# A change to a kernel

A Trainium2 kernel in raw Bass. Each change is traced through the code before it is run; then its result is given, and at the end why.

## The inputs

The reference program's inputs, by name, type and shape:

~~~text
x: float32 [32, 128, 128]
cond_1024: float32 [32, 128]
L0_cond_W_z: float32 [128, 128]
L0_cond_U_z: float32 [128, 128]
L0_cond_C_z: float32 [128, 128]
L0_cond_b_z: float32 [128]
L0_cond_W_r: float32 [128, 128]
L0_cond_U_r: float32 [128, 128]
L0_cond_C_r: float32 [128, 128]
L0_cond_b_r: float32 [128]
L0_cond_W: float32 [128, 128]
L0_cond_U: float32 [128, 128]
L0_cond_C: float32 [128, 128]
L0_cond_b: float32 [128]
L0_attn_W_in: float32 [128, 648]
L0_attn_conv_w: float32 [384, 16]
L0_attn_conv_b: float32 [384]
L0_attn_dt_bias: float32 [8]
L0_attn_A_log: float32 [8]
L0_attn_D: float32 [8]
L0_attn_init_states: float32 [8, 32, 64]
L0_attn_norm_w: float32 [256]
L0_attn_W_out: float32 [256, 128]
L0_attn_W_nl: float32 [128, 128]
L0_attn_b_nl: float32 [128]
L0_cond2_WQ_w: float32 [128, 1024]
L0_cond2_WQ_b: float32 [1024]
L0_cond2_WK_w: float32 [128, 1024]
L0_cond2_WK_b: float32 [1024]
L0_cond2_WV_w: float32 [128, 1024]
L0_cond2_WV_b: float32 [1024]
L0_cond2_WO_w: float32 [1024, 128]
L0_cond2_WO_b: float32 [128]
L0_ffn_router_kernel_DE: float32 [128, 8]
L0_ffn_kernel_gating_EDF: float32 [8, 128, 256]
L0_ffn_kernel_up_EDF: float32 [8, 128, 256]
L0_ffn_kernel_down_EFD: float32 [8, 256, 128]
L1_cond_Wx: float32 [128, 512]
L1_cond_Wh: float32 [128, 512]
L1_cond_b: float32 [512]
L1_attn_wq: float32 [128, 128]
L1_attn_bq: float32 [128]
L1_attn_wk: float32 [128, 128]
L1_attn_bk: float32 [128]
L1_attn_wv: float32 [128, 128]
L1_attn_bv: float32 [128]
L1_attn_wo: float32 [128, 128]
L1_attn_bo: float32 [128]
L1_attn_rel_bias: float32 [32, 16]
L1_cond2_Wx: float32 [128, 512]
L1_cond2_Wh: float32 [128, 512]
L1_cond2_b: float32 [512]
L1_ffn_sw1: float32 [128, 256]
L1_ffn_sw2: float32 [128, 256]
L1_ffn_sw3: float32 [256, 128]
L1_ffn_ew1: float32 [8, 128, 256]
L1_ffn_ew2: float32 [8, 128, 256]
L1_ffn_ew3: float32 [8, 256, 128]
L1_ffn_rw: float32 [128, 8]
L1_ffn_rb: float32 [8]
~~~

## The kernel

This version passes the check below. Parts that the changes do not touch are left out, as marked.

~~~python
import concourse.bass as bass
from concourse import mybir
from contextlib import ExitStack
from itertools import chain
import struct
F32 = mybir.dt.float32
F32R = mybir.dt.float32r
BF16 = mybir.dt.bfloat16
ALU = mybir.AluOpType
ACT = mybir.ActivationFunctionType
AX = mybir.AxisListType
NB, T, D = 32, 128, 128
# ... lines 13 to 21 left out
    def inc(self, name, *key, by=1):
        self.value[name] = self.value.get(name, 0) + by
        if self.counting:
            self.place[(name, *key)] = self.value[name]
        return self.sem(name), by
    def dma(self, name, *key):
        return self.inc(name, *key, by=16)
    def at(self, name, *key):
        if self.counting:
            return self.sem(name), 1
        return self.sem(name), self.place[(name, *key)]
# ... lines 33 to 40 left out
def weave(*lanes):
    lanes = [x if isinstance(x, tuple) else (x, 1) for x in lanes]
    while lanes:
        for lane in list(lanes):
            for _ in range(lane[1]):
                try:
                    next(lane[0])
# ... lines 48 to 50 left out
def bc(ap, axis, n):
    a = ap.unsqueeze(axis)
    shape = list(a.shape)
    shape[axis] = n
    return a.broadcast_to(shape)
def mm(e, out, lhsT, rhs, start, stop):
    return e.matmul(out, lhsT, rhs, start=start, stop=stop, skip_group_check=True)
# ... lines 58 to 61 left out
def mmh(e, out, o, w, h):
    for j in range(0, 128, 32):
        last = mm(e, out[j:j + 32, o:o + 32], w[:, j:j + 32], h, False, True)
    return last
def act(e, out, in_, func, bias=0.0, scale=1.0):
    return e.activation(out, in_, func, bias=bias, scale=scale)
def stt(e, out, a, s, b, op0, op1):
    return e.scalar_tensor_tensor(out=out, in0=a, scalar=s, in1=b, op0=op0, op1=op1)
def ts(e, out, a, s1, op0, s2=None, op1=None):
    if op1 is None:
        return e.tensor_scalar(out, a, s1, None, op0)
    return e.tensor_scalar(out, a, s1, s2, op0, op1)
def red(e, out, a, op):
    return e.tensor_reduce(out, a, axis=AX.X, op=op)
# ... lines 76 to 107 left out
class Kernel:
    def __init__(self, nc, ctx, I, out):
        self.nc, self.ctx, self.I, self.out = nc, ctx, I, out
        self.sig = Signals(nc, ctx)
        self.at, self.inc, self.dma = self.sig.at, self.sig.inc, self.sig.dma
        sb = self.sb
        self.X = sb("X", [128, NB, T])
        self.G = sb("G", [128, NB, T])
        self.bank = [ctx.enter_context(nc.psum_tensor(f"B{i}", [128, 512], F32)) for i in range(8)]
# ... lines 117 to 119 left out
        with nc.sbuf_tensor("work", [128, 74 * 256], F32) as self.work:
            pass
# ... lines 122 to 131 left out
    def sb(self, name, shape, dt=F32):
        return self.ctx.enter_context(self.nc.sbuf_tensor(name, shape, dt))
# ... lines 134 to 138 left out
        t, at = base
# ... lines 140 to 149 left out
    def then(self, e, instruction, name, *key):
        instruction.then_inc(*self.inc(name, *key))
        e.wait_ge(*self.at(name, *key))
    def tensor(self, e):
        self.load_pe(e)
        weave(self.gru_pe(e), self.mprep_pe(e))
        weave((self.mdt_pe(e), 2), chain(self.mamba_pe(e, 0), self.cprep_pe(e)), self.mamba_pe(e, 1), self.conv_pe(e))
# ... lines 157 to 160 left out
    def scalar(self, e):
        self.load_act(e)
        weave(self.gru_act(e), self.mprep_act(e))
        weave((self.mdt_act(e), 2), chain(self.mamba_act(e, 0), self.cprep_act(e)), self.mamba_act(e, 1), self.conv_act(e))
# ... lines 165 to 169 left out
    def vector(self, e):
        self.load_dve(e)
        weave(self.gru_dve(e), self.mprep_dve(e))
        weave((self.mdt_dve(e), 2), chain(self.mamba_dve(e, 0), self.cprep_dve(e)), self.mamba_dve(e, 1), self.conv_dve(e))
# ... lines 174 to 193 left out
    def lay_constants(self):
        sb = self.sb
        self.ident = sb("ident", [128, 128])
        self.identb = sb("identb", [128, 128], BF16)
# ... lines 198 to 209 left out
    def constants_pool(self, e):
        at, inc, then = self.at, self.inc, self.then
        then(e, e.memset(self.ident[:], 0.0), "const", "zero")
        then(e, sel(e, self.ident[:], self.ident[:], ALU.not_equal, 1.0, 0, [[-1, 128]], 1), "const", "ident")
        e.tensor_copy(self.identb[:], self.ident[:]).then_inc(*inc("const", "identb"))
        then(e, e.memset(self.ones[:], 1.0), "const", "ones")
        sel(e, self.tri[:], self.ones[:], ALU.is_ge, 0.0, 0, [[1, 128]], -1).then_inc(*inc("const", "tri"))
        sel(e, self.low[:], self.ones[:], ALU.is_gt, 0.0, 0, [[-1, 128]], 1).then_inc(*inc("const", "low"))
        e.wait_ge(*at("const", "tri"))
        ts(e, self.triq[:], self.tri[:], 0.25, ALU.mult).then_inc(*inc("const", "triq"))
    def late_constants_pool(self, e):
        inc, then = self.inc, self.then
        then(e, sel(e, self.blk[:], self.ones[:, 0:2], ALU.is_ge, 0.0, 0, [[-64, 2]], 1), "const", "blk0")
        sel(e, self.blk[:], self.blk[:], ALU.is_ge, 0.0, 63, [[64, 2]], -1).then_inc(*inc("const", "blk"))
        yield
        then(e, e.memset(self.selc[:], 0.0), "const", "selc0")
        for part in range(3):
            yield
            then(e, sel(e, self.selc[:], self.selc[:], ALU.not_equal, 1.0, -16 * part, [[-1, 16], [0, 64]], 1),
                 "const", "selc", part)
        yield
        then(e, e.memset(self.h3[:], 0.5), "const", "h30")
        sel(e, self.h3[:], self.h3[:], ALU.not_equal, 1.0, -2, [[0, 1]], 1).then_inc(*inc("const", "h3"))
        for x in range(8):
            yield
            e.memset(self.rev[:, x:x + 1], float(8 - x)).then_inc(*inc("const", "rev"))
        for part in self.lind_pool(e):
            yield
    def load_sp(self, e):
        I, dma = self.I, self.dma
        e.dma_start(self.cond[:], I["cond_1024"]).then_inc(*dma("ld.cond"))
        for i, n in enumerate(GATES):
            e.dma_start(self.gw[:, i, :], I[n]).then_inc(*dma("ld.gates"))
        for i, n in enumerate(("L0_cond_b_z", "L0_cond_b_r", "L0_cond_b")):
            e.dma_start(self.gb[:, i:i + 1], col(I[n])).then_inc(*dma("ld.gates"))
# ... lines 245 to 248 left out
    def load_x(self, e, u):
        src = self.I["x"][u * 8:u * 8 + 8].rearrange("b t d -> t b d")
        e.dma_start(self.xt[:, u * 8:u * 8 + 8, :], src).then_inc(*self.dma(f"ld.x{u}"))
    def load_pe(self, e):
        at, inc = self.at, self.inc
        e.wait_ge(*at("ld.cond"))
        e.wait_ge(*at("const", "ident"))
        e.transpose(self.bank[0][:, 0:32], self.cond[:], self.ident[0:32, 0:32]).then_inc(*inc("condt"))
        for u in range(8):
            B = self.bank[2 + u % 4]
            if u % 2 == 0:
                e.wait_ge(*at(f"ld.x{u // 2}"))
            if u >= 4:
                e.wait_ge(*at(("xin.act", "xin.dve")[u % 2], u - 4))
            for j in range(4):
                last = e.transpose(B[:, j * 128:(j + 1) * 128], self.xt[:, 4 * u + j, :], self.ident[:])
            last.then_inc(*inc("xt", u))
    def load_act(self, e):
        at, inc = self.at, self.inc
        self.load_x(e, 0)
        self.load_x(e, 2)
        e.wait_ge(*at("condt"))
        act(e, self.condT[:], self.bank[0][:, 0:32], ACT.Copy).then_inc(*inc("condT", 1))
        act(e, self.condT2[:], self.bank[0][:, 0:32], ACT.Copy, scale=2.0).then_inc(*inc("condT", 2))
        for u in range(0, 8, 2):
            e.wait_ge(*at("xt", u))
            act(e, flat(self.X, UNITS[u]), self.bank[2 + u % 4][:], ACT.Copy).then_inc(*inc("xin.act", u))
    def load_dve(self, e):
        at, inc = self.at, self.inc
        for u in range(1, 8, 2):
            e.wait_ge(*at("xt", u))
            e.tensor_copy(flat(self.X, UNITS[u]), self.bank[2 + u % 4][:]).then_inc(*inc("xin.dve", u))
    def lay_gru(self):
        sb = self.sb
        self.gw = sb("gw", [128, 9, 128])
# ... lines 284 to 314 stand in the diff
        e.wait_ge(*at("gru.w", "w"))
        e.wait_ge(*at("condT", 2))
        for g in range(3):
            last = mm(e, self.bank[6][:, g * 32:g * 32 + 32], gw[:, 6 + g, :], self.condT[:], True, True)
        last.then_inc(*inc("gru.cond"))
# ... lines 320 to 340 stand in the diff
        for g in range(3):
# ... lines 342 to 383 stand in the diff
    def lay_mamba(self):
        sb = self.sb
        self.win = sb("win", [128, 648])
        self.wout = sb("wout", [128, 2, 128])
        self.wnl = sb("wnl", [128, 128])
        self.bnl = sb("bnl", [128, 1])
        self.nw = sb("nw", [128, 2])
        self.cw = sb("cw", [128, 3, 16])
        self.cb = sb("cb", [128, 3])
        self.dtb = sb("dtb", [128, 8])
        self.alog = sb("alog", [128, 8])
        self.dcol = sb("dcol", [128, 2])
        self.dg = sb("dg", [128, 2, 128])
        self.h0 = sb("h0", [128, 2, 64])
        self.h0T = sb("h0T", [64, 256])
        self.tap = self.area([self.work, 74 * 256 - 3 * NT * 128], [128, 3 * NT, 128])
        w = [self.work, 0]
        ar = lambda *s, dt=F32: self.area(w, list(s), dt)
        self.cvb = [ar(128, 3, 512) for _ in range(4)]
        self.c0b = [ar(128, 512) for _ in range(3)]
        self.XP = [ar(128, 4, 144) for _ in range(3)]
# ... lines 405 to 410 left out
            m = {"E": [self.area(wc, [128, 8, 128]) for _ in range(2)], "z": [self.area(wc, [128, 256]) for _ in range(2)]}
            m |= {"xdt": ar(128, 256), "cbm": ar(128, 128), "y4": ar(128, 4, 256), "sq": self.area(c, [128, 256]),
                  "ss": ar(128, 4), "yT": ar(128, 2, 512), "tm": ar(128, 512)}
            self.mw.append(m)
    def mprep_load(self, e):
        I = self.I
        pairs = [(self.win[:], I["L0_attn_W_in"]),
                 (self.wout[:], I["L0_attn_W_out"].rearrange("(c p) n -> p c n", p=128)),
                 (self.wnl[:], I["L0_attn_W_nl"]),
                 (self.bnl[:], col(I["L0_attn_b_nl"])),
                 (self.cw[:], I["L0_attn_conv_w"].rearrange("(c p) k -> p c k", p=128)),
                 (self.dtb[:], bc(I["L0_attn_dt_bias"], 0, 128)),
                 (self.alog[:], bc(I["L0_attn_A_log"], 0, 128)),
                 (self.h0[:], I["L0_attn_init_states"].rearrange("(c h) q n -> (h q) c n", c=2))]
        for c in range(2):
            pairs.append((self.nw[:, c:c + 1], col(I["L0_attn_norm_w"][c * 128:c * 128 + 128])))
            for j in range(4):
                pairs.append((self.dcol[32 * j:32 * j + 32, c:c + 1],
                              bc(I["L0_attn_D"][4 * c + j:4 * c + j + 1], 0, 32)))
        for c in range(3):
            pairs.append((self.cb[:, c:c + 1], col(I["L0_attn_conv_b"][c * 128:c * 128 + 128])))
# ... lines 432 to 438 stand in the diff
            last = e.transpose(self.bank[1][0:64, c * 128:c * 128 + 128], self.h0[:, c, :], self.ident[:])
        last.then_inc(*self.inc("mprep.h0"))
# ... lines 441 to 449 stand in the diff
            yield
        e.wait_ge(*at("ld.mamba"))
        for c in range(2):
            ts(e, self.wout[:, c, :], self.wout[:, c, :], self.nw[:, c:c + 1], ALU.mult)
        self.then(e, ts(e, self.dcol[:], self.dcol[:], 0.5, ALU.mult), "mprep.dve", "D")
        e.wait_ge(*at("const", "ident"))
        for c in range(2):
            ts(e, self.dg[:, c, :], self.ident[:], self.dcol[:, c:c + 1], ALU.mult)
        for c in range(3):
            for k in range(NT):
                if c + k == 0:
                    e.wait_ge(*at("xt", 7))
                ts(e, self.tap[:, c * NT + k, :], self.ident[:], self.cw[:, c, k:k + 1], ALU.mult)
                if k % 2:
                    yield
        e.wait_ge(*at("mprep.act", "A"))
        ts(e, self.alog[:], self.alog[:], -1.0, ALU.mult).then_inc(*inc("mprep.dve", "A"))
    def mdt_pe(self, e):
# ... lines 468 to 474 stand in the diff
        last.then_inc(*self.inc("mdt.pe", "x"))
        for _ in range(12):
            yield
        e.wait_ge(*at("mdt.dve", "a"))
        e.wait_ge(*at("const", "tri"))
        P2 = B[:, 256:512].rearrange("p (b h) -> p b h", h=8)
        mm(e, P2, self.tri[:], self.adt, True, True).then_inc(*self.inc("mdt.pe", "c"))
    def mdt_act(self, e):
        at = self.at
        e.wait_ge(*at("mdt.dve", "e"))
        act(e, self.q1, self.q1, ACT.Exp).then_inc(*self.inc("mdt.act", "e"))
        for _ in range(12):
            yield
        e.wait_ge(*at("mdt.pe", "c"))
        P2 = self.bank[0][:, 256:512].rearrange("p (b h) -> p b h", h=8)
        act(e, self.ec, P2, ACT.Exp).then_inc(*self.inc("mdt.act", "c"))
    def mdt_dve(self, e):
        at, then = self.at, self.then
        P = self.bank[0][:, 0:256].rearrange("p (b h) -> p b h", h=8)
        x, ex, z, q, a = self.dth, self.q1, self.q2, self.q3, self.adt
        e.wait_ge(*at("mdt.pe", "x"))
        then(e, e.tensor_tensor(x, P, bc(self.dtb[:], 1, NB), ALU.add), "mdt.dve", "x")
        stt(e, ex, x, -1.0, x, ALU.mult, ALU.min).then_inc(*self.inc("mdt.dve", "e"))
        yield
        e.wait_ge(*at("mdt.act", "e"))
        then(e, ts(e, z, ex, 2.0, ALU.add), "mdt.dve", "z2")
# ... lines 501 to 504 left out
        then(e, ts(e, q, ex, 1 / 19, ALU.mult, 1 / 17, ALU.add), "mdt.dve", "q")
        for k in (15, 13, 11, 9, 7, 5, 3, 1):
            then(e, e.tensor_tensor(q, q, ex, ALU.mult), "mdt.dve", "qm", k)
            then(e, ts(e, q, q, 1.0 / k, ALU.add), "mdt.dve", "qa", k)
            yield
        e.tensor_tensor(q, q, z, ALU.mult)
        then(e, ts(e, x, x, 0.0, ALU.max, 0.5, ALU.mult), "mdt.dve", "xp")
        then(e, e.tensor_tensor(x, x, q, ALU.add), "mdt.dve", "dt")
        yield
        then(e, e.tensor_tensor(a, x, bc(self.alog[:], 1, NB), ALU.mult), "mdt.dve", "ah")
        ts(e, a, a, 2.0, ALU.mult).then_inc(*self.inc("mdt.dve", "a"))
        yield
    def conv_pe(self, e):
        at, inc = self.at, self.inc
        BI, BT = self.bank[6], self.bank[7]
        e.wait_ge(*at("gru.g", T - 1))
        e.wait_ge(*at("mprep.dve", "A"))
        n = 0
        for u in range(8):
            for c in range(3):
                X = self.XP[n % 3]
                if n:
                    e.wait_ge(*at("conv.x", n - 1))
                mm(e, BI[:], self.win[:, 256 + c * 128:384 + c * 128], flat(self.G, UNITS[u]), True, True).then_inc(
# ... lines 529 to 534 left out
                for k in range(NT):
                    last = mm(e, BT[:], self.tap[:, c * NT + k, :], X[:, :, 1 + k:129 + k], k == 0, k == NT - 1)
# ... lines 537 to 542 left out
    def conv_act(self, e):
        at, inc = self.at, self.inc
# ... lines 545 to 551 left out
        def tanh(n):
# ... lines 553 to 555 left out
            act(e, self.cth[n % 2], self.cvb[n // 3 % 4][:, n % 3, :], ACT.Tanh, scale=0.5).then_inc(*inc("conv.th", n))
# ... lines 557 to 576 left out
        for _ in range(4):
            yield
        tanh(n - 1)
    def conv_dve(self, e):
        at, inc = self.at, self.inc
        def silu(n):
            u, c, th = n // 3, n % 3, self.cth[n % 2]
            cv, C0 = self.cvb[u % 4], self.c0b[u % 3]
            e.wait_ge(*at("conv.th", n))
            if c < 2:
                stt(e, cv[:, c, :], th, 1.0, cv[:, c, :], ALU.add, ALU.mult).then_inc(*inc("conv.silu", n))
            else:
                if u >= 3:
                    e.wait_ge(*at(f"mw{(u - 3) % 2}.pe", "y", (u - 3) // 2 * 4 + 3))
                stt(e, C0[0:64, :], th[64:128, :], 1.0, cv[64:128, c, :], ALU.add, ALU.mult).then_inc(*inc("conv.silu", "C"))
                stt(e, cv[0:64, c, :], th[0:64, :], 1.0, cv[0:64, c, :], ALU.add, ALU.mult).then_inc(*inc("conv.silu", n))
        for _ in range(4):
            yield
        n = 0
        for u in range(8):
            for c in range(3):
                X, acc = self.XP[n % 3], self.cvb[u % 4][:, c, :].rearrange("p (b t) -> p b t", b=4)
# ... lines 599 to 602 left out
                for k in range(NT, 16):
                    if k > NT:
                        e.wait_ge(*at("conv.acc", n, k - 1))
                    stt(e, acc, X[:, :, 1 + k:129 + k], self.cw[:, c, k:k + 1], acc, ALU.mult, ALU.add).then_inc(
# ... lines 607 to 620 left out
        for _ in range(MAMBA_UNIT_TURNS[wk][i]):
            yield
    def mamba_pe(self, e, wk):
        at, inc = self.at, self.inc
        m, pe, dve, a = self.mw[wk], f"mw{wk}.pe", f"mw{wk}.dve", f"mw{wk}.act"
        B0, B1, B2 = self.bank[3 * wk:3 * wk + 3]
        def sums(n):
# ... lines 628 to 631 left out
            if n > 4 and n % 4 == 1:
                e.wait_ge(*at(dve, "X", n // 4 - 1))
# ... lines 634 to 637 left out
        def gate(n):
            e.wait_ge(*at(a, "ex", n, 0))
            mm(e, B1[:, 0:256], self.G[:, UNITS[wk + 2 * (n // 4)][n % 4], :], self.win[:, 0:256], True, True).then_inc(
                *inc(pe, "z", n))
        def cross(n):
# ... lines 643 to 648 left out
            for c in range(2):
                last = e.transpose(B2[:, c * 128:c * 128 + 128], cv[:, c, t_], self.ident[:])
            last.then_inc(*inc(pe, "bc", n))
        for _ in range(MAMBA_DT_TURNS):
            yield
        e.wait_ge(*at("const", "low"))
# ... lines 655 to 661 left out
        for i in range(4):
# ... lines 663 to 697 left out
            for h in range(2):
# ... lines 699 to 705 left out
                for j in (2 * h, 2 * h + 1):
                    for c in range(2):
                        last = e.transpose(B2[:, j % 2 * 256 + c * 128:j % 2 * 256 + c * 128 + 128],
                                           m["y4"][:, j, c * 128:c * 128 + 128], self.ident[:])
# ... lines 710 to 723 left out
    def mamba_act(self, e, wk):
        at, inc = self.at, self.inc
# ... lines 726 to 734 left out
        def exps(n):
            ef = m["E"][n % 2].rearrange("p h t -> p (h t)")
            for i, B in enumerate((B1, B2)):
                e.wait_ge(*at(pe, "lo", n, i))
                act(e, ef[:, 512 * i:512 * i + 512], B[:], ACT.Exp).then_inc(*inc(me, "ex", n, i))
        def gate(n):
# ... lines 741 to 743 left out
            act(e, m["z"][n % 2], B1[:, 0:256], ACT.Tanh, scale=0.5).then_inc(*inc(me, "z", n))
# ... lines 745 to 752 left out
        for _ in range(MAMBA_DT_TURNS):
            yield
        e.wait_ge(*at("mdt.dve", "a"))
        e.wait_ge(*at("const", "tri"))
# ... lines 757 to 764 left out
        for i in range(4):
# ... lines 766 to 801 left out
            act(e, m["tm"][:], m["tm"][:], ACT.Sqrt).then_inc(*inc(me, "ts", i))
            for _ in range(3):
                yield
    def mamba_dve(self, e, wk):
        at, inc, then = self.at, self.inc, self.then
        m, pe, me, a = self.mw[wk], f"mw{wk}.pe", f"mw{wk}.dve", f"mw{wk}.act"
        B0, B1, B2 = self.bank[3 * wk:3 * wk + 3]
        def gate(n):
            z = m["z"][n % 2]
            e.wait_ge(*at(a, "z", n))
            stt(e, z, z, 1.0, B1[:, 0:256], ALU.add, ALU.mult).then_inc(*inc(me, "zz", n))
        for _ in range(MAMBA_DT_TURNS + 4):
# ... lines 814 to 816 left out
        e.wait_ge(*at("const", "triq"))
        for i in range(4):
# ... lines 819 to 823 left out
            for j in range(4):
# ... lines 825 to 828 left out
                e.wait_ge(*at(pe, "bc", n))
# ... lines 830 to 837 left out
                e.tensor_tensor(E, E, bc(m["cbm"][:], 1, 8), ALU.mult).then_inc(*inc(me, "e", n))
# ... lines 839 to 858 left out
            for j in range(4):
                ts(e, m["y4"][:, j, :], m["y4"][:, j, :], m["ss"][:, j:j + 1], ALU.mult).then_inc(*inc(me, "n", i, j))
# ... lines 861 to 868 left out
            e.wait_ge(*at(a, "ts", i))
# ... lines 870 to 872 left out
            stt(e, flat(self.X, ub), B1[:], self.bnl[:], flat(self.X, ub), ALU.add, ALU.add).then_inc(*inc(me, "X", i))
            yield
    def mamba_pool(self, e, wk):
        for i in range(4):
            ub = UNITS[wk + 2 * i]
            e.wait_ge(*self.at(f"mw{wk}.dve", "X", i))
            e.tensor_tensor(flat(self.X, ub), flat(self.X, ub), flat(self.G, ub), ALU.add).then_inc(
# ... lines 880 to 884 left out
        sb = self.sb
# ... lines 886 to 911 left out
    def cond2_biases_load(self, e):
        I = self.I
        e.dma_start(self.bo[:], col(I["L0_cond2_WO_b"])).then_inc(*self.dma("ld.cb"))
        for c in range(8):
            for d, n in ((self.ckc[:, 0, :], "L0_cond2_WQ_b"), (self.ckc[:, 1, :], "L0_cond2_WK_b"),
                         (self.bv, "L0_cond2_WV_b")):
                e.dma_start(d[:, c:c + 1], col(I[n][c * 128:c * 128 + 128])).then_inc(*self.dma("ld.cb"))
    def mamba_end(self, e):
        for wk in range(2):
            e.wait_ge(*self.at(f"mw{wk}.pool", "X", 3))
    def mamba_first_end(self, e):
        e.wait_ge(*self.at("mw0.pool", "X", 3))
        e.wait_ge(*self.at("conv.silu", 23))
    def cprep_load(self, e, queue):
        W = lambda n: self.I[n].rearrange("k (c m) -> k c m", c=8)
        self.mamba_first_end(e)
        if queue == "scalar":
            e.dma_start(self.WK, W("L0_cond2_WK_w")).then_inc(*self.dma("ld.cw1"))
            e.dma_start(self.WQ, W("L0_cond2_WQ_w")).then_inc(*self.dma("ld.cw3"))
        else:
            e.dma_start(self.WV, W("L0_cond2_WV_w")).then_inc(*self.dma("ld.cw2"))
# ... lines 933 to 946 left out
    def cprep_pe(self, e):
        at, inc, bank = self.at, self.inc, self.bank
        yield
        self.mamba_first_end(e)
        e.wait_ge(*at("ld.cw1"))
        e.wait_ge(*at("ld.cw2"))
# ... lines 953 to 956 left out
        e.wait_ge(*at("ld.cw3"))
# ... lines 958 to 964 left out
        e.wait_ge(*at("ld.cw4"))
# ... lines 966 to 986 left out
        at, inc = self.at, self.inc
# ... lines 988 to 1010 left out
        for B, x, name in ((self.bank[0], self.Gak, "Gak"), (self.bank[1], self.cak, "cak")):
# ... lines 1012 to 1014 left out
    def cprep_dve(self, e):
        at, inc = self.at, self.inc
# ... lines 1017 to 1019 left out
        e.wait_ge(*at("ld.cb"))
# ... lines 1021 to 1027 left out
        e.tensor_copy(self.bqb, bc(self.ckc[:, 0, :], 2, 128)).then_inc(*inc("cprep.dve", "bqb"))
        yield
        yield
        for i, W in enumerate((self.WQ, self.WK)):
            for h in range(2):
                d = self.wqk[i][h]
                e.wait_ge(*at("cprep.act", "w", i, h))
                e.tensor_tensor(d[1][:], W[:, 4 * h:4 * h + 4, :].rearrange("p c m -> p (c m)"), d[0][:].bitcast(F32),
                                ALU.subtract).then_inc(*inc("cprep.dve", "w", i, h))
# ... lines 1037 to 1055 left out
    def cond2_pe(self, e, wk):
        at, inc = self.at, self.inc
# ... lines 1058 to 1060 left out
        for _ in range(COND2_LAG * wk):
# ... lines 1062 to 1065 left out
        e.wait_ge(*at("const", "blk"))
        for i in range(4):
# ... lines 1068 to 1076 left out
            if i:
                e.wait_ge(*at(a, "G", i - 1))
# ... lines 1079 to 1103 left out
            e.wait_ge(*at(dve, "A", i))
# ... lines 1105 to 1140 left out
    def cond2_act(self, e, wk):
        at, inc = self.at, self.inc
# ... lines 1143 to 1145 left out
        for _ in range(COND2_LAG * wk):
            yield
        e.wait_ge(*at(f"cd{wk}.pool"))
        def split(i):
            if i:
                e.wait_ge(*at(pe, "q", i - 1, 7))
            act(e, self.gr[wk][0][:], flat(self.X, UNITS[wk + 2 * i]), ACT.Copy).then_inc(*inc(a, "x", i))
        split(0)
        for i in range(4):
# ... lines 1155 to 1172 left out
            act(e, m["sc"], m["sc"], ACT.Exp, scale=0.125).then_inc(*inc(a, "e", i))
# ... lines 1174 to 1189 left out
            act(e, flat(self.G, un), Bs[:], ACT.Identity, bias=self.bo[:]).then_inc(*inc(a, "G", i))
            yield
    def cond2_dve(self, e, wk):
        at, inc, then = self.at, self.inc, self.then
        m, pe, dve, a = self.cd[wk], f"cd{wk}.pe", f"cd{wk}.dve", f"cd{wk}.act"
        KP, pr, sc, R = m["KP"], m["pr"], m["sc"], m["R"]
        four = lambda x: x.rearrange("p (b t) -> p b t", b=4)
# ... lines 1197 to 1199 left out
        S3, R3 = Sv[:, :, 1:4, :], Rv[:, :, 1:4, :]
        for _ in range(COND2_LAG * wk):
            yield
        def split(i):
            e.wait_ge(*at(a, "x", i))
            e.tensor_tensor(self.gr[wk][1][:], flat(self.X, UNITS[wk + 2 * i]), self.gr[wk][0][:].bitcast(F32),
                            ALU.subtract).then_inc(*inc(dve, "x", i))
        split(0)
        for i in range(4):
# ... lines 1209 to 1235 left out
            e.tensor_tensor(sc, sc, bc(m["m"], 2, 4), ALU.subtract).then_inc(*inc(dve, "sm", i))
# ... lines 1237 to 1247 left out
            e.tensor_copy(Av[:, :, :, 2, :], R3).then_inc(*inc(dve, "A", i))
            yield
            yield
            for c in range(8):
                if c == 4 and i < 3:
                    split(i + 1)
                for j in range(3):
                    n = 24 + 3 * c + j
                    B = self.cond2_ring(wk, 43 * i + 19 + 3 * c + j)
# ... lines 1257 to 1263 left out
                    e.tensor_tensor(four(pr[n % 5]), four(B[:]), KP[:, c, :, j:j + 128], ALU.mult).then_inc(
# ... lines 1265 to 1267 left out
                if c in (3, 7):
# ... lines 1269 to 1271 left out
                    e.tensor_tensor(av, av, pr[(24 + 3 * c + 2) % 5], ALU.add).then_inc(*inc(dve, "att", i, c))
# ... lines 1273 to 1276 left out
    def cond2_pool(self, e, wk):
        at, inc = self.at, self.inc
# ... lines 1279 to 1286 left out
        for _ in range(COND2_LAG * wk):
            yield
        for i in range(4):
            for _ in range(29):
                yield
            for c in range(8):
# ... lines 1293 to 1303 left out
                e.tensor_tensor(av, u0, u1, ALU.add).then_inc(*inc(f"cd{wk}.pool", i, c))
                if c not in (3, 7):
                    e.wait_ge(*at(f"cd{wk}.pool", i, c))
                    e.wait_ge(*at(dve, "v", i, c, 2))
                    e.tensor_tensor(av, av, u2, ALU.add).then_inc(*inc(f"cd{wk}.pool", "att", i, c))
# ... lines 1309 to 1313 left out
        sb = self.sb
# ... lines 1315 to 1322 left out
        self.hh = [ar(128, 512) for _ in range(4)]
# ... lines 1324 to 1334 left out
        sb = self.sb
# ... lines 1336 to 1343 left out
    def lind_pool(self, e):
        then = self.then
        e.memset(self.b3[:], 0.0).then_inc(*self.inc("const", "b3"))
# ... lines 1347 to 1367 left out
    def cond2_end(self, e):
        for wk in range(2):
            e.wait_ge(*self.at(f"cd{wk}.act", "G", 3))
    def weight_load(self, e, li, x):
        I = self.I
# ... lines 1373 to 1376 left out
        for dst, src in ((w[:, 0:256], g), (w[:, 256:512], u),
                         (w[:, 512:768].rearrange("p (c d) -> p c d", c=2), d.rearrange("(c f) d -> f c d", c=2))):
            e.dma_start(dst, src).then_inc(*self.dma(f"ld.we{x}", li))
    def lstm_load(self, e, li):
        I, n = self.I, ("L1_cond", "L1_cond2")[li]
        wx, wh = (I[n + x].rearrange("k (g e) -> k g e", g=4) for x in ("_Wx", "_Wh"))
        b = I[n + "_b"].rearrange("(g e) -> g e", g=4)
        for to, of in ((slice(0, 2), slice(0, 2)), (slice(2, 3), slice(3, 4)), (slice(3, 4), slice(2, 3))):
            e.dma_start(self.lw[:, to, :], wx[:, of, :]).then_inc(*self.dma("ld.lstm", li))
            e.dma_start(self.lw[:, 4 + to.start:4 + to.stop, :], wh[:, of, :]).then_inc(*self.dma("ld.lstm", li))
            e.dma_start(self.b4[to, :], b[of]).then_inc(*self.dma("ld.lstm", li))
    def mix_early_sp(self, e, li):
        I = self.I
        e.dma_start(self.rw[li][:], I[("L0_ffn_router_kernel_DE", "L1_ffn_rw")[li]]).then_inc(*self.dma("ld.rw", li))
        if li:
            e.dma_start(self.rb[:], bc(I["L1_ffn_rb"], 0, 128)).then_inc(*self.dma("ld.rb"))
            e.wait_ge(*self.at("l.dve", "h", 0, T - 1))
        self.lstm_load(e, li)
    def mix_sp(self, e, li):
        at, dma, E = self.at, self.dma, 8 + li
# ... lines 1397 to 1402 left out
        def gate(u, x):
# ... lines 1404 to 1407 left out
            e.dma_start(self.Wb[n % 4], bc(self.wdr[u % 2][x], 0, 128)).then_inc(*dma(f"wb{n % 4}", li, n))
# ... lines 1409 to 1433 left out
    def lstm_prep_pool(self, e, li):
        inc, lw = self.inc, self.lw
        e.wait_ge(*self.at("ld.lstm", li))
# ... lines 1437 to 1442 left out
    def lstm_prep_dve(self, e, li):
        at, inc, then = self.at, self.inc, self.then
        b3, b4, r4, q4 = self.b3, self.b4, self.r4, self.q4
        e.wait_ge(*at("ld.lstm", li))
        e.wait_ge(*at("const", "h3"))
        e.wait_ge(*at("const", "b3"))
# ... lines 1449 to 1457 left out
    def lstm_inputs_pe(self, e, li, q):
        B, BO = self.lstm_banks(q)
        B3, B1 = (x.rearrange("p (s g b) -> p s g b", s=4, b=32) for x in (B[:, 0:384], BO[:, 0:128]))
        xq = self.X[:, :, 4 * q:4 * q + 4].rearrange("p b s -> p s b")
# ... lines 1462 to 1470 left out
    def lstm_step_pe(self, e, li, t, strips):
        at, inc = self.at, self.inc
        if t == 0:
# ... lines 1474 to 1479 left out
            hp = self.condT2[:]
        else:
            e.wait_ge(*at("l.dve", "h", li, t - 1))
            hp = self.G[:, :, t - 1]
        B, BO = self.lstm_banks(t // 4)
# ... lines 1485 to 1495 left out
    def lstm_gates_act(self, e, li, t):
        B, BO = self.lstm_banks(t // 4)
        e.wait_ge(*self.at("l.pe", "z", li, t))
        act(e, self.lth[:, 0:96], B[:, t % 4 * 96:t % 4 * 96 + 96], ACT.Tanh).then_inc(*self.inc("l.act", "a", li, t))
        e.wait_ge(*self.at("l.pe", "o", li, t))
        act(e, self.lth[:, 128:160], BO[:, t % 4 * 32:t % 4 * 32 + 32], ACT.Tanh).then_inc(*self.inc("l.act", "o", li, t))
    def lstm_cell_act(self, e, li, t):
        e.wait_ge(*self.at("l.dve", "D", li, t))
        act(e, self.ltc[:], self.lth[:, 96:128], ACT.Tanh, scale=0.5).then_inc(*self.inc("l.act", "c", li, t))
    def lstm_step_dve(self, e, li, t):
        at, inc, th, pq = self.at, self.inc, self.lth, self.lpq
# ... lines 1507 to 1510 left out
        stt(e, th[:, 96:128], pq[:, 32:64], 0.5, pq[:, 0:32], ALU.mult, ALU.add).then_inc(*inc("l.dve", "D", li, t))
        e.wait_ge(*at("l.act", "c", li, t))
        stt(e, self.G[:, :, t], th[:, 128:160], 1.0, self.ltc[:], ALU.add, ALU.mult).then_inc(*inc("l.dve", "h", li, t))
# ... lines 1514 to 1532 left out
    def route_exp_act(self, e, li, u, x):
        e.wait_ge(*self.at("m.dve", ("sub", "q")[x], li, u))
        r = self.rt[("pr", "q1")[x]]
        act(e, r, r, ACT.Exp).then_inc(*self.inc("m.act", "ex", li, u, x))
# ... lines 1537 to 1541 left out
    def route_max_dve(self, e, li, u):
        at, inc, then, R = self.at, self.inc, self.then, self.rt
        n, pr, m1 = "m.dve", R["pr"], R["m1"]
        P = self.bank[7][:, 0:32].rearrange("p (i x) -> p i x", x=8)
        e.wait_ge(*at("m.pe", "lg", li, u))
        if li:
            e.wait_ge(*at("ld.rb"))
# ... lines 1549 to 1552 left out
        e.tensor_tensor(pr, pr, bc(m1, 2, 8), ALU.subtract).then_inc(*inc(n, "sub", li, u))
    def route_top_dve(self, e, li, u):
        at, inc, then, R = self.at, self.inc, self.then, self.rt
# ... lines 1556 to 1565 left out
        e.wait_ge(*at("const", "rev"))
# ... lines 1567 to 1582 left out
        if li:
            e.tensor_tensor(q1, m1, m2, ALU.add).then_inc(*inc(n, "q", li, u))
        else:
            e.tensor_tensor(q1, m2, m1, ALU.subtract).then_inc(*inc(n, "q", li, u))
        yield
    def route_weight_dve(self, e, li, u):
        at, inc, then, R = self.at, self.inc, self.then, self.rt
# ... lines 1590 to 1608 left out
        e.tensor_tensor(f1, f1, f2, ALU.add).then_inc(*inc(n, "W", li, u))
        yield
    def unit_split_act(self, e, li, u):
# ... lines 1612 to 1615 left out
        act(e, self.tokens(self.gr[u % 2][0][:]), self.chunk(self.G, u), ACT.Copy).then_inc(*self.inc("m.act", "gr", li, u))
    def unit_split_dve(self, e, li, u):
        d = self.gr[u % 2]
        e.wait_ge(*self.at("m.act", "gr", li, u))
        e.tensor_tensor(self.tokens(d[1][:]), self.chunk(self.G, u), self.tokens(d[0][:].bitcast(F32)), ALU.subtract).then_inc(
            *self.inc("m.dve", "gr", li, u))
    def weight_hi_act(self, e, li, x, c=slice(0, 768)):
        e.wait_ge(*self.at(f"ld.we{x}", li))
# ... lines 1624 to 1626 left out
    def mix_pe(self, e, li):
        at, inc, E = self.at, self.inc, 8 + li
        BG, BU, BO = self.bank[2], self.bank[3], self.bank[6]
        self.bank7_free = None
        if li == 0:
            self.cond2_end(e)
            e.wait_ge(*at("ld.rw", 0))
# ... lines 1634 to 1636 left out
        for beat, k, t in self.beats(li):
# ... lines 1638 to 1644 left out
            if k is not None:
# ... lines 1646 to 1654 left out
                mm3(e, BG[:], [p[:, fc * 128:fc * 128 + 128] for p in w], b, True, True).then_inc(*inc("m.pe", "G", li, k))
                if k:
                    e.wait_ge(*at("m.dve", "hh", li, k - 1))
# ... lines 1658 to 1676 left out
        for _ in prep:
            pass
    def mix_act(self, e, li):
        at, inc, E = self.at, self.inc, 8 + li
# ... lines 1681 to 1689 left out
        for beat, k, t in self.beats(li):
# ... lines 1691 to 1704 left out
            if 0 <= j < 16 * E:
                e.wait_ge(*at("m.dve", "hh", li, j))
                if j >= 4:
                    e.wait_ge(*at("m.pe", "d", li, j - 4))
                act(e, self.hr[j % 4][0][:], self.hh[j % 4], ACT.Copy).then_inc(*inc("m.act", "h", li, j))
            if t is not None:
                self.lstm_cell_act(e, li, t)
            if k is not None:
                e.wait_ge(*at("m.pe", "G", li, k))
                if k >= 2:
                    e.wait_ge(*at("m.dve", "pu" if self.unit_of(li, k - 2)[1] < 8 else "hh", li, k - 2))
# ... lines 1716 to 1731 left out
        for _ in prep:
            pass
    def mix_dve(self, e, li):
        at, inc, E = self.at, self.inc, 8 + li
        BU, BO = self.bank[3], self.bank[6]
# ... lines 1737 to 1748 left out
        for beat, k, t in self.beats(li):
# ... lines 1750 to 1756 left out
            if 0 <= j < 16 * E:
                hr = self.hr[j % 4]
                e.wait_ge(*at("m.act", "h", li, j))
                e.tensor_tensor(hr[1][:], self.hh[j % 4], hr[0][:].bitcast(F32), ALU.subtract).then_inc(*inc("m.dve", "h", li, j))
            if k is not None:
# ... lines 1762 to 1773 left out
                h.then_inc(*inc("m.dve", "hh", li, k))
# ... lines 1775 to 1779 left out
            if d % (2 * E) == 2 * E - 1 and 0 <= u < 8:
# ... lines 1781 to 1784 left out
                e.tensor_tensor(self.tokens(self.ot) if li else Xu, Xu, O, ALU.add).then_inc(*inc("m.dve", "x", li, u))
# ... lines 1786 to 1801 left out
        for _ in prep:
# ... lines 1803 to 1841 left out
    def aprep_load(self, e):
        I = self.I
        for dst, src in ([(self.araw[:, i, :], I["L1_attn_w" + c]) for i, c in enumerate("qkvo")] +
# ... lines 1845 to 1848 left out
            e.dma_start(dst, src).then_inc(*self.dma("ld.attn"))
    def aprep_pe(self, e):
        at, inc, B = self.at, self.inc, self.bank[7]
        e.wait_ge(*at("ld.attn"))
# ... lines 1853 to 1858 left out
        mm(e, B[:, 0:1], self.awT[3], self.abv, True, True).then_inc(*inc("aprep.pe", "bv"))
# ... lines 1860 to 1870 left out
    def aprep_act(self, e):
        at, inc, B = self.at, self.inc, self.bank[7]
# ... lines 1873 to 1878 left out
        for g in range(8):
# ... lines 1880 to 1882 left out
            act(e, d, B[:].rearrange("p (q h) -> p q h", h=16), ACT.Copy).then_inc(*inc("aprep.act", "b", g))
            yield
    def aprep_dve(self, e):
        at, inc, then, rel, relb = self.at, self.inc, self.then, self.rel, self.relb
        e.wait_ge(*at("ld.attn"))
# ... lines 1888 to 1899 left out
        e.tensor_tensor(self.ab[:, 3:4], self.ab[:, 3:4], self.bank[7][:, 0:1], ALU.add).then_inc(*inc("aprep.dve", "bo"))
        yield
    def attn_begin(self, e):
        e.wait_ge(*self.at("l.dve", "h", 0, T - 1))
# ... lines 1904 to 1909 left out
    def attn_pe(self, e):
        at, inc, bank = self.at, self.inc, self.bank
        B1, B2, BV, M0, M1 = bank[0:2], bank[2:4], bank[4:6], bank[6], bank[7]
        Mb = M1[:].bitcast(BF16)
        for s, n2, n1, pair in self.attn_slots():
# ... lines 1915 to 1934 left out
            if n1 is not None:
# ... lines 1936 to 1940 left out
                B = B1[n1 % 2]
# ... lines 1942 to 1962 left out
            if 0 <= n < 128:
                u, x = n // 8, n % 8
                i, g = x // 4, x % 4
                B = BV[u % 2]
# ... lines 1967 to 1982 left out
    def attn_act(self, e):
        at, inc = self.at, self.inc
        B2, M0, M1 = self.bank[2:4], self.bank[6], self.bank[7]
        for s, n2, n1, pair in self.attn_slots():
# ... lines 1987 to 1998 left out
            if n2 is not None:
                e.wait_ge(*at("at.dve", "b", n2))
                p = self.aP[n2 % 4].rearrange("p h q -> p (h q)")
                act(e, p, p, ACT.Exp).then_inc(*inc("at.act", "e", n2))
# ... lines 2003 to 2024 left out
    def attn_dve(self, e):
        at, inc, then = self.at, self.inc, self.then
        B1, B2, BV, nm = self.bank[0:2], self.bank[2:4], self.bank[4:6], self.anm
        self.attn_begin(e)
        for s, n2, n1, pair in self.attn_slots():
            if n2 is not None:
# ... lines 2031 to 2034 left out
                e.tensor_tensor(self.aP[n2 % 4].rearrange("p h q -> p (h q)"), B2[n2 % 2][:],
                                self.bT[:, 4 * g:4 * g + 4, :].rearrange("p h q -> p (h q)"), ALU.add).then_inc(
# ... lines 2037 to 2047 left out
            if u is not None:
                B = BV[u % 2]
# ... lines 2050 to 2053 left out
                e.tensor_tensor(self.aO, B[:, 0:256], self.arc, ALU.mult).then_inc(*inc("at.dve", "o", u))
            u = pair(-A_OUT - 1)
            if u is not None:
                Xu = flat(self.X, PAIRS[u])
                e.wait_ge(*at("at.pe", "wo", u))
                stt(e, Xu, BV[u % 2][:, 0:256], self.ab[:, 3:4], Xu, ALU.add, ALU.add).then_inc(*inc("at.dve", "x", u))
    def afill_pool(self, e):
        inc, then = self.inc, self.then
# ... lines 2062 to 2078 left out
        at, inc, then = self.at, self.inc, self.then
# ... lines 2080 to 2104 left out
        at, dma = self.at, self.dma
# ... lines 2106 to 2163 left out
~~~

## The check

Each version is built for the chip and then run in the instruction-level simulator with its race detector on. The run must end, and the outputs must be finite and agree with the reference within bounds. A version can fail by a data race, a semaphore race, a deadlock, NaN or inf, wrong values, a read of memory that it has not written, or a refusal by the build. The simulator fills memory that was never written with NaN and refuses most reads of bytes that still belong to an earlier tile.

## Change 1, to the kernel above

~~~diff
--- before.py
+++ after.py
@@ -284,31 +284,32 @@
         self.gb = sb("gb", [128, 3])
         self.gV = sb("gV", [128, 3, 32])
         self.gh = [sb(f"gh{i}", [128, 32]) for i in range(2)]
+        self.gn = sb("gn", [128, 2, 128])
         self.gth = sb("gth", [128, 2, 32])
         self.ghh = sb("ghh", [128, 32])
         self.grh = sb("grh", [128, 32])
-        self.gz = sb("gz", [128, 32])
-        self.ga = sb("ga", [128, 32])
+        self.gq = sb("gq", [128, 32])
         self.gzh = sb("gzh", [128, 32])
-    def gru_banks(self, q):
-        return self.bank[6 + q % 2], self.bank[4 + q % 2]
-    def gru_inputs_pe(self, e, q):
+    def gru_banks(self, t):
+        x = 4 * (t // 8 % 2) + 2 * (t % 2)
+        return self.bank[x], self.bank[x + 1]
+    def gru_inputs_pe(self, e, g, odd):
         at = self.at
-        BR, BZ = self.gru_banks(q)
-        R3 = BR[:, 0:256].rearrange("p (s g b) -> p s g b", s=4, g=2)
-        Z3 = BZ[:, 0:128].rearrange("p (s b) -> p s b", s=4)
-        xq = self.X[:, :, 4 * q:4 * q + 4].rearrange("p b s -> p s b")
-        if q >= 2:
-            e.wait_ge(*at("gru.hh", 4 * q - 5))
-        mm(e, BR[:, 0:256].rearrange("p (s c) -> p s c", s=4), self.ident[:],
-           bc(self.gV[:, 1:3, :].rearrange("p g b -> p (g b)"), 1, 4), True, False)
-        mm(e, Z3, self.ident[:], bc(self.gV[:, 0, :], 1, 4), True, False)
-        yield
-        mm(e, R3[:, :, 0, :], self.gw[:, 1, :], xq, False, False)
-        yield
-        mm(e, R3[:, :, 1, :], self.gw[:, 2, :], xq, False, False)
-        yield
-        mm(e, Z3, self.gw[:, 0, :], xq, False, False)
+        BR, BZ = self.gru_banks(8 * g + odd)
+        R, H, Z = BR[:, 0:128], BR[:, 128:256], BZ[:, 0:128]
+        four = lambda P: P.rearrange("p (s b) -> p s b", s=4)
+        xq = self.X[:, :, 8 * g + odd:8 * g + 8:2].rearrange("p b s -> p s b")
+        if g >= 2:
+            e.wait_ge(*at("gru.hh", 8 * g - 9))
+        mm(e, BR[:, 0:256].rearrange("p (g s b) -> p g s b", g=2, s=4), self.ident[:],
+           bc(self.gV[:, 1:3, :], 2, 4), True, False)
+        yield
+        mm(e, four(R), self.gw[:, 1, :], xq, False, False)
+        yield
+        mm(e, four(H), self.gw[:, 2, :], xq, False, False)
+        yield
+        mm(e, four(Z), self.ident[:], bc(self.gV[:, 0, :], 1, 4), True, False)
+        mm(e, four(Z), self.gw[:, 0, :], xq, False, False)
         yield
     def gru_pe(self, e):
         at, inc, gw = self.at, self.inc, self.gw
@@ -320,21 +321,34 @@
         e.wait_ge(*at("gru.V", 2))
         e.wait_ge(*at("xin.act", 6))
         e.wait_ge(*at("xin.dve", 7))
-        for _ in self.gru_inputs_pe(e, 0):
+        for _ in self.gru_inputs_pe(e, 0, 0):
             pass
         for t in range(T):
-            if t % 4 == 0 and t + 4 < T:
-                ahead = self.gru_inputs_pe(e, t // 4 + 1)
-            BR, BZ = self.gru_banks(t // 4)
-            o, oz = (t % 4) * 64, (t % 4) * 32
-            hp = self.gh[(t + 1) % 2][:]
-            e.wait_ge(*at("gru.h", t - 1))
-            mmh(e, BR, o, gw[:, 4, :], hp).then_inc(*inc("gru.r", t))
-            mmh(e, BZ, oz, gw[:, 3, :], hp).then_inc(*inc("gru.z", t))
+            g = t // 8
+            BR, BZ = self.gru_banks(t)
+            o = t % 8 // 2 * 32
+            e.wait_ge(*at("gru.k", t - 1))
+            mmh(e, BR, o, gw[:, 4, :], self.gzh[:]).then_inc(*inc("gru.r", t))
+            mmh(e, BZ, o, gw[:, 3, :], self.gzh[:]).then_inc(*inc("gru.z", t))
+            if t == 0:
+                for _ in self.gru_inputs_pe(e, 0, 1):
+                    pass
+            if t % 8 == 0 and t + 8 < T:
+                ahead = chain(self.gru_inputs_pe(e, g + 1, 0), self.gru_inputs_pe(e, g + 1, 1))
+            next(ahead, None)
             e.wait_ge(*at("gru.rh", t))
-            mmh(e, BR, o + 32, gw[:, 5, :], self.grh[:]).then_inc(*inc("gru.u", t))
-            next(ahead, None)
-            yield
+            mmh(e, BR, o + 128, gw[:, 5, :], self.grh[:]).then_inc(*inc("gru.u", t))
+            if t + 1 < T:
+                NR, NZ = self.gru_banks(t + 1)
+                o = (t + 1) % 8 // 2 * 32
+                e.wait_ge(*at("gru.q", t))
+                mmh(e, NR, o, self.gn[:, 1, :], self.gq[:])
+                mmh(e, NZ, o, self.gn[:, 0, :], self.gq[:])
+            self.gru_warm_pe(e, g)
+            yield
+    def gru_warm_pe(self, e, g):
+        B = self.gru_banks(8 * g + 9)[1]
+        mm(e, B[:, 256:512].rearrange("p (a c) -> p a c", a=2), self.identb[:], bc(self.identb[:], 1, 2), False, True)
     def gru_act(self, e):
         at, inc, th = self.at, self.inc, self.gth
         e.wait_ge(*at("gru.cond"))
@@ -342,42 +356,47 @@
             act(e, self.gV[:, g, :], self.bank[6][:, g * 32:g * 32 + 32], ACT.Identity,
                 bias=self.gb[:, g:g + 1]).then_inc(*inc("gru.V", g))
         for t in range(T):
-            BR, BZ = self.gru_banks(t // 4)
-            o, oz = (t % 4) * 64, (t % 4) * 32
+            BR, BZ = self.gru_banks(t)
+            o = t % 8 // 2 * 32
             e.wait_ge(*at("gru.r", t))
             act(e, th[:, 1, :], BR[:, o:o + 32], ACT.Tanh).then_inc(*inc("gru.tr", t))
             e.wait_ge(*at("gru.z", t))
-            act(e, th[:, 0, :], BZ[:, oz:oz + 32], ACT.Tanh).then_inc(*inc("gru.tz", t))
+            act(e, th[:, 0, :], BZ[:, o:o + 32], ACT.Tanh).then_inc(*inc("gru.tz", t))
             e.wait_ge(*at("gru.u", t))
-            act(e, self.ghh[:], BR[:, o + 32:o + 64], ACT.Tanh).then_inc(*inc("gru.hh", t))
+            act(e, self.ghh[:], BR[:, o + 128:o + 160], ACT.Tanh).then_inc(*inc("gru.hh", t))
             yield
     def gru_dve(self, e):
-        at, inc, then, gw, gb, th = self.at, self.inc, self.then, self.gw, self.gb, self.gth
+        at, inc, gw, gb, th = self.at, self.inc, self.gw, self.gb, self.gth
         e.wait_ge(*at("ld.gates"))
-        for i in (0, 1, 3, 4, 5, 6, 7):
+        for i in (0, 1):
+            ts(e, self.gn[:, i, :], gw[:, 3 + i, :], -0.125, ALU.mult)
+        for i in (0, 1, 6, 7):
             ts(e, gw[:, i, :], gw[:, i, :], 0.5, ALU.mult)
+        for i in (3, 4, 5):
+            ts(e, gw[:, i, :], gw[:, i, :], 0.25, ALU.mult)
         ts(e, gb[:, 0:2], gb[:, 0:2], 0.5, ALU.mult).then_inc(*inc("gru.w", "w"))
+        e.memset(self.gzh[:], 0.0).then_inc(*inc("gru.k", -1))
         e.memset(self.gh[1][:], 0.0).then_inc(*inc("gru.h", -1))
         for t in range(T):
             hp, hn = self.gh[(t + 1) % 2][:], self.gh[t % 2][:]
+            e.wait_ge(*at("gru.h", t - 1))
             e.wait_ge(*at("gru.tr", t))
             stt(e, self.grh[:], th[:, 1, :], 1.0, hp, ALU.add, ALU.mult).then_inc(*inc("gru.rh", t))
             e.wait_ge(*at("gru.tz", t))
-            then(e, ts(e, self.gz[:], th[:, 0, :], 0.5, ALU.mult, 0.5, ALU.add), "gru.w", "z", t)
-            then(e, e.tensor_tensor(self.ga[:], self.gz[:], hp, ALU.mult), "gru.w", "zh", t)
-            e.tensor_tensor(self.ga[:], hp, self.ga[:], ALU.subtract).then_inc(*inc("gru.w", "a", t))
+            stt(e, self.gq[:], th[:, 0, :], -1.0, hp, ALU.add, ALU.mult).then_inc(*inc("gru.q", t))
             e.wait_ge(*at("gru.hh", t))
-            then(e, e.tensor_tensor(self.gzh[:], self.gz[:], self.ghh[:], ALU.mult), "gru.w", "zhh", t)
+            stt(e, self.gzh[:], th[:, 0, :], 1.0, self.ghh[:], ALU.add, ALU.mult).then_inc(*inc("gru.k", t))
             if t >= 2:
                 e.wait_ge(*at("gru.g", t - 2))
-            e.tensor_tensor(hn, self.gzh[:], self.ga[:], ALU.add).then_inc(*inc("gru.h", t))
+            e.wait_ge(*at("gru.k", t))
+            stt(e, hn, self.gq[:], -0.5, self.gzh[:], ALU.mult, ALU.add).then_inc(*inc("gru.h", t))
             yield
     def gru_pool(self, e):
         at, inc = self.at, self.inc
         rest = self.late_constants_pool(e)
         for t in range(T):
             e.wait_ge(*at("gru.h", t))
-            e.tensor_copy(self.G[:, :, t], self.gh[t % 2][:]).then_inc(*inc("gru.g", t))
+            ts(e, self.G[:, :, t], self.gh[t % 2][:], 0.5, ALU.mult).then_inc(*inc("gru.g", t))
             if t > 4:
                 next(rest, None)
             yield
@@ -432,7 +451,7 @@
         for d, s in pairs:
             e.dma_start(d, s).then_inc(*self.dma("ld.mamba"))
     def mprep_pe(self, e):
-        for _ in range(14):
+        for _ in range(T - 6):
             yield
         e.wait_ge(*self.at("ld.mamba"))
         for c in range(2):
@@ -441,9 +460,12 @@
     def mprep_act(self, e):
         for _ in range(14):
             yield
+        e.wait_ge(*self.at("ld.mamba"))
+        act(e, self.alog[:], self.alog[:], ACT.Exp).then_inc(*self.inc("mprep.act", "A"))
+        for _ in range(T - 20):
+            yield
         e.wait_ge(*self.at("mprep.h0"))
         act(e, self.h0T[:], self.bank[1][0:64, 0:256], ACT.Copy, scale=0.5).then_inc(*self.inc("mprep.act", "h0"))
-        act(e, self.alog[:], self.alog[:], ACT.Exp).then_inc(*self.inc("mprep.act", "A"))
     def mprep_dve(self, e):
         at, inc = self.at, self.inc
         for _ in range(8):
@@ -468,7 +490,7 @@
         at, B = self.at, self.bank[0]
         e.wait_ge(*at("gru.g", T - 1))
         e.wait_ge(*at("mprep.dve", "A"))
-        e.wait_ge(*at("mprep.act", "A"))
+        e.wait_ge(*at("mprep.act", "h0"))
         P = B[:, 0:256].rearrange("p (b h) -> p b h", h=8)
         for b in range(NB):
             last = mm(e, P[:, b, :], self.G[:, b, :], self.win[:, 640:648], True, True)
~~~

### Trace

1. Hunks in order.
- Buffers: `gn` [128,2,128] and `gq` are new; `gz` and `ga` go.
- `gru_banks(t)` now covers all eight banks; `gru_inputs_pe(g, odd)` fills four steps of one parity.
- `gru_pe`: h-products come from `gzh` and `gq`; waits on `gru.k` and `gru.q`; new `gru_warm_pe` reads `identb` and writes PSUM columns 256:512.
- `gru_act`: new banks and offsets.
- `gru_dve`: new scales, `gn`, and semaphores `gru.k` and `gru.q`; four `gru.w` increments go.
- `gru_pool`: scales by 0.5 into `G`.
- `mprep_pe`, `mprep_act`: h0 moves late, and A moves ahead of h0.
- `mdt_pe`: waits for h0 instead of A.

2. Algebra. Does `gh` holding H = 2h keep every product right? `grh` = (tr+1)H = 4rh, times 0.25·W5, gives the needed rh·W5. `gq` = (tz-1)H = -4(1-z)h, and `gzh` = (tz+1)hh = 2z·hh. Then `stt(e, hn, self.gq[:], -0.5, self.gzh[:], ALU.mult, ALU.add)` gives 2(1-z)h + 2z·hh = 2h'. The next gates need 0.5·W·h' = 0.25·W·H' = 0.25·W·gzh - 0.125·W·gq, which is what `gw` 3 and 4 and `gn` supply. `gn[0]` is from gw 3 (z) and `gn[1]` from gw 4 (r), used for `NZ` and `NR`. The `gn` reads precede the in-place 0.25 scaling on the same queue. `ts(e, self.G[:, :, t], ..., 0.5` restores h. Values hold.

3. Layout. `bc(self.gV[:, 1:3, :], 2, 4)` is [128,2,4,32], matching `(g s b)` with R at 0:128 and H at 128:256. `8 * g + odd:8 * g + 8:2` gives four steps for either parity; for g=15, odd, it gives 121, 123, 125, 127. Offset `t % 8 // 2 * 32` runs 0, 0, 32, 32, ..., 96, 96. These fit.

4. Input schedule. `ahead` has eight yields. For t=0..3 it fills banks 4 and 5; for t=4..7 banks 6 and 7. At t=7 `NR` needs t=8, banks 4 and 5, filled by t=3. At t=8 `NR` needs t=9, banks 6 and 7, filled at t=7. At t=0 the odd inputs (banks 2 and 3) are issued before `NR` for t=1. From t=120 nothing new is made and `next(ahead, None)` is harmless. Each R or Z bank gets one `start=True` before its accumulations, so no bits are lost.

5. Bank reuse. Filling group 2 waits `gru.hh` 7, the last reader of group 0; the general wait is `8 * g - 9`. First uses: bank 0 follows `condT` 2, banks 2 to 5 follow `xin.act` 6 and `xin.dve` 7, and bank 6 follows `gru.V` 2. While ACT reads `BR` for tr, PE writes `BZ`; u into `BR` waits `gru.rh`, after tr. While ACT reads hh, PE writes the other parity's banks. No same-bank overlap is found; the Trainium skill's PSUM page makes such an overlap an error.

6. Recurrent buffers. `gzh` of step t is written after tz(t), hence after the PE reads in r(t) and z(t). `gq` at t+1 is written after tz(t+1), hence after the `NR`/`NZ` matmuls, which precede r(t+1) in PE order. `hn` waits `gru.k` t; the `gq` write precedes that increment on the FIFO Vector queue. The new `e.wait_ge(*at("gru.h", t - 1))` covers reads of `hp`. Pool's read of the old `gh` is covered by `gru.g` t-2. The increments for t=-1 exist for both `gru.k` and `gru.h`. No cycle: `gru.q` t needs tz(t) and the earlier `gru.h` t-1, and `gru.hh` t needs u(t), issued before the `gru.q` wait.

7. Moved mprep work. `mprep_pe` yields 122 times, so its transposes into bank 1 follow t=122, a step of group 15 using banks 4 to 7. Bank 1's last ACT read, tz(118), is earlier in the chain. ACT yields 14 + 108 = 122 times, then waits `mprep.h0`; PE needs nothing later from ACT before issuing it. `mprep.act` is now A=1, h0=2, so the wait for h0 in `mdt_pe` covers both. The `ld.mamba` wait is placed before the `alog` Exp.

8. Warm matmul output. `gru_banks(8 * g + 9)[1]` is bank 7 for even g and bank 3 for odd g. ACT's last read there, tz(8g-1), precedes `gru.k` 8g-1, which PE has waited for. Columns 256:512 are not read by the recurrence, and later first matmuls shown use `start=True`. For g=0, bank 7 has no earlier matmul in the printed code, so `start=False` meets the initial written bits. If they are clear the product overwrites; if they are set it adds onto unwritten data. The Trainium skill says all bits are set after `nrt_init`; the simulator's initial bits are not stated. The result there is not consumed, so this stays a small risk.

9. Warm matmul operand. Who writes `identb` before its first PE read at t=0? `e.tensor_copy(self.identb[:], self.ident[:]).then_inc(*inc("const", "identb"))` runs on Pool and takes `const` to 3. PE's only printed `const` wait up to then is `e.wait_ge(*at("const", "ident"))`, value 2. That covers the producer of `ident`, not the following copy.

10. Is there another path? PE's waits before the first warm matmul are `ld.cond`, `ld.x*`, `xin.*`, `gru.w`, `condT`, `gru.V`, `gru.k` -1, `gru.rh` 0 and `gru.q` 0. The compute ones come from ACT and DVE, whose chains lead back to PE and to DMAs: `gru.rh` 0 needs tr(0), `gru.q` 0 needs tz(0), and `gru.w` needs `ld.gates`. The first use of a Pool result in the recurrence is `e.wait_ge(*at("gru.g", t - 2))` at t=2, which reaches PE through `gru.h` 2 and the next step. So the early warm reads of `identb` are not ordered after Pool's write by any printed line. The issuers of x blocks 1 and 3 are left out; a load issued by Pool after its constants, or by another engine behind a wait for them, could supply the edge. Likely timing makes the copy finish long before, so values would be right, but the Trainium skill's overview states that engines synchronize only through semaphores.

11. Weighing. Arithmetic, bank rotation, recurrence buffers and the moved h0 all close. The first fault met is the unordered PE read of `identb` in `gru_warm_pe` at t=0 against Pool's `tensor_copy`. It does not depend on data, only on whether an unseen line orders Pool before PE or the detector credits a later counter value. The bank 7 written bits rank second. The forecast is a data race on `identb`, with a pass the main alternative.

Verdict before the run: it fails with a data race (chance of passing: 42 in 100).

### Result

The version failed with a data race.

~~~text
RaceCondition: Single-core race (core 0)
READ(identb) without proper synchronization with prior op WRITE(identb) which is Pool instruction #8, but this READ is only synchronized with Pool instructions through #7.
Prior Instruction I-34537 :  PL TensorCopy wait:S[s_const]>=2 out=[dt.bfloat16@identb_set:[[128, 128], [1, 128]]] in=[dt.float32@ident_set:[[128, 128], [1, 128]]]  update:S[s_const]++1
Current Instruction I-137 :  PE Matmult out=[dt.float32@B7_set+256:[[512, 128], [1, 256]]] in=[dt.bfloat16@identb_set:[[128, 128], [0, 2], [1, 128]], dt.bfloat16@identb_set:[[128, 128], [1, 128]]] start_tensor_calc=False stop_tensor_calc=True tile_size=(128, 128) tile_position=(0, 0) 
~~~

## Trying a fix

Steps 9 and 10 found this fault. In the message, Pool instruction #8 is the TensorCopy into identb, and #7 is as far as PE Matmult I-137 is ordered. PE needs the const count for identb, 3, before the first warm matmul.

~~~diff
--- before.py
+++ after.py
@@ -322,4 +322,5 @@
         e.wait_ge(*at("xin.act", 6))
         e.wait_ge(*at("xin.dve", 7))
+        e.wait_ge(*at("const", "identb"))
         for _ in self.gru_inputs_pe(e, 0, 0):
             pass
~~~

The new wait precedes every call of gru_warm_pe, so all its reads of identb follow the Pool copy. Pool needs nothing from the recurrence to reach that count, and later const increments follow it in Pool order, so neither a deadlock nor a semaphore race is expected. The remaining risk is the start=False write to bank 7 at t=0, together with faults that the first race hid. A pass is more likely than not. Chance of passing: 84 in 100.

The patched version stopped with an error in the simulator.

~~~text
RuntimeError: I-138: start=False matmul into B7 where no matmul of this kernel has set or cleared has_written, so whether it accumulates depends on what an earlier kernel left behind; that is only well-defined onto zeroed PSUM (memset it first, or use start=True)
~~~

### A second try, on top of the first

The identb race is gone; a fault it hid now shows. I-138 is a start=False matmul into B7. At t=0, gru_warm_pe takes gru_banks(9)[1], bank 7, before any printed matmul there, as step 8 saw. The change's `False, True` in that call leaves accumulation to old has_written bits. The bank needs one start=True matmul first. The call at t=0 may be it, but not every call of g=0: at t=7, next(ahead) fills Z in bank 7 just before the warm call, so start=True for all of g=0 would clear the bits of Z, and the NZ product for t=9 would overwrite its inputs. For g=1 the call turns to bank 3, where the transposes and the Z fill at t=0 have already used start=True. Every other group's call follows such a matmul too.

~~~diff
--- before.py
+++ after.py
@@ -346,9 +346,9 @@
                 mmh(e, NR, o, self.gn[:, 1, :], self.gq[:])
                 mmh(e, NZ, o, self.gn[:, 0, :], self.gq[:])
-            self.gru_warm_pe(e, g)
-            yield
-    def gru_warm_pe(self, e, g):
+            self.gru_warm_pe(e, g, t == 0)
+            yield
+    def gru_warm_pe(self, e, g, first):
         B = self.gru_banks(8 * g + 9)[1]
-        mm(e, B[:, 256:512].rearrange("p (a c) -> p a c", a=2), self.identb[:], bc(self.identb[:], 1, 2), False, True)
+        mm(e, B[:, 256:512].rearrange("p (a c) -> p a c", a=2), self.identb[:], bc(self.identb[:], 1, 2), first, True)
     def gru_act(self, e):
         at, inc, th = self.at, self.inc, self.gth
~~~

At t=0 bank 7 holds no open sum, so start=True clears nothing needed and makes the bits known. The warm calls from t=1 to t=6 add onto finite values, and the Z fill at t=7 clears the bits again for its own group. No wait or count changes. The remaining risk is a later fault that the two early stops hid, in the moved h0 work or in a left-out line. A pass is likely. Chance of passing: 86 in 100.

The patched version passed the check.

The runs confirm that the wait ended the `identb` race and that the start flag at t = 0 ended the `B7` refusal; the patched version passed and was not run on a chip. Both hunks cure their faults. The start flag was run only together with the wait. The wait adds one early order of PE after Pool, which the read needs; all the warm matmuls stay.

## Why change 1 failed

The rule for the race comes from the message and the Trainium skill's overview: engines synchronize only through semaphores, so a wait for the value of `ident` does not cover the copy that follows it. Before the change `gru_pe` had no warm matmul and did not read `identb`.

The second rule is the simulator's: a `start=False` matmul needs bits that a matmul of the same kernel has set or cleared, or zeroed PSUM. The Trainium skill's PSUM page agrees that the bits persist from one kernel to the next. Before the change, the inputs for q = 1 opened bank 7 with `start=True` ahead of every product there.

On a chip the missing edge would let PE read `identb` before it is written, and the first warm matmul could add onto what an earlier kernel left. The recurrence never reads columns 256:512, so harm to an output is not shown (not run); later users of these banks are partly left out.

The trace in hindsight. The forecast was right. Steps 9 and 10 decided it, with the values 3 and 2 and the absence of another path.

Step 10 left one doubt on left-out lines: the issuers of x blocks 1 and 3 might have supplied the edge. The message settles it, since the read is covered only through Pool #7. Its remark that the copy would likely finish long before is a guess, not run.

Step 8's doubt, `start=False` on bank 7 with no earlier matmul, was a second fault that the race hid. The step saw the form but weighed it as a small risk because the result is not consumed. The run of the first try shows that the simulator refuses such a write whether or not its result is read. The patched version sets the start flag at t = 0 only.

To carry over. When a change adds an early read of a constant, compare the semaphore value that the reading engine has waited for with the value raised by that constant's own producer; a wait for the previous constant on the same counter does not cover it, and without another path of waits the read races. When it adds a matmul whose result nobody reads, check all the same that it has `start=True`, or that an earlier matmul of the kernel has set or cleared the bits there, or that the PSUM it writes was zeroed first; and check that no `start=True` clears the bits of an open sum.
